# A change to a kernel

A Trainium2 kernel in Tile for eight cores. Each change is traced through the code before it is run; then its result is given, and at the end why.

## The inputs

From the reference program:

~~~python
kernel_name = 'mk_adaln_ffn_d1_seqx_r4_3d3f42'
~~~

The reference program's inputs, by name, type and shape, before any split over the cores:

~~~text
x: bfloat16 [64, 64, 256]
cond_256: bfloat16 [64, 64]
L0_cond_rms_w: bfloat16 [256]
L0_cond_wg_W: bfloat16 [256, 8]
L0_cond_wg_b: bfloat16 [8]
L0_cond_gg_W: bfloat16 [64, 8]
L0_cond_gg_b: bfloat16 [8]
L0_cond_W1: bfloat16 [8, 256, 512]
L0_cond_b1: bfloat16 [8, 512]
L0_cond_W2: bfloat16 [8, 512, 512]
L0_cond_b2: bfloat16 [8, 512]
L0_cond_W3: bfloat16 [8, 512, 256]
L0_cond_b3: bfloat16 [8, 256]
L0_ffn_weight: bfloat16 [256, 256]
L0_ffn_bias: bfloat16 [256]
~~~

## The kernel

This version passes the check below.

~~~python
from concourse import bass, mybir
from concourse.libnrt import PhysicalAddress, get_dma_mask_from_physical, logical_to_physical_core_id
F32 = mybir.dt.float32
BF16 = mybir.dt.bfloat16
FP16 = mybir.dt.float16
U32 = mybir.dt.uint32
I32 = mybir.dt.int32
ACT = mybir.ActivationFunctionType
OP = mybir.AluOpType
AX = mybir.AxisListType
ENG = mybir.EngineType
GROUPS = [list(range(8))]
MAGIC = 1536.0
CAP = 256
CHUNK = 128
def input_shard_spec():
    ax = ("core_a", "core_b", "hbm")
    return {"x": (ax, None, None), "cond_256": (ax, None)}
def kernel(tc, ins, outs):
    nc = tc.nc
    out = outs[0]
    x, cond = ins["x"], ins["cond_256"]
    E = 8
    V, S, T, G, D = nc.vector, nc.scalar, nc.tensor, nc.gpsimd, nc.sync
    with (
        tc.sbuf_pool(name="const", bufs=1) as const,
        tc.sbuf_pool(name="act", bufs=2) as actp,
        tc.psum_pool(name="pacc", bufs=1) as pacc,
        tc.psum_pool(name="ps", bufs=6) as ps,
    ):
        def ptile(shape, dt, name):
            return ps.tile(shape, dt, name=name, tag="ps")
        xk = const.tile([128, 4, 256], BF16, name="xk")
        wg = const.tile([128, 2, 8], BF16, name="wg")
        rw = const.tile([128, 2], BF16, name="rw")
        condb = const.tile([8, 64], BF16, name="condb")
        gg = const.tile([66, 8], BF16, name="gg")
        b12 = const.tile([16, 512], BF16, name="b12")
        b3b = const.tile([8, 256], BF16, name="b3b")
        fw = const.tile([128, 2, 256], BF16, name="fw")
        fb = const.tile([128, 256], BF16, name="fb")
        W1a = const.tile([128, E, 2, 512], BF16, name="W1a")
        W2a = const.tile([128, E, 4, 512], BF16, name="W2a")
        W3a = const.tile([128, E, 4, 256], BF16, name="W3a")
        W1s, W2s, W3s = ([w[:, e] for e in range(E)] for w in (W1a, W2a, W3a))
        def load_expert(e):
            D.dma_start(out=W1s[e], in_=ins["L0_cond_W1"][e].rearrange("(p c) m -> p c m", c=2))
            D.dma_start(out=W2s[e], in_=ins["L0_cond_W2"][e].rearrange("(p c) m -> p c m", c=4))
            D.dma_start(out=W3s[e], in_=ins["L0_cond_W3"][e].rearrange("(p c) m -> p c m", c=4))
        with tc.manual_schedule(engines={ENG.SP}):
            D.dma_start(out=xk[:], in_=x[:, :, :].rearrange("b s h -> (b s) h").rearrange("(p t) h -> p t h", t=4))
            D.dma_start(out=wg[:], in_=ins["L0_cond_wg_W"][:, :].rearrange("(p c) e -> p c e", c=2))
            D.dma_start(out=rw[:], in_=ins["L0_cond_rms_w"][:].rearrange("(p c) -> p c", c=2))
            D.dma_start(out=condb[:], in_=cond[:, :])
            D.dma_start(out=gg[0:64, :], in_=ins["L0_cond_gg_W"][:, :])
            D.dma_start(out=b12[0:8, :], in_=ins["L0_cond_b1"][:, :])
            D.dma_start(out=b12[8:16, :], in_=ins["L0_cond_b2"][:, :])
            load_expert(0)
            D.dma_start(out=b3b[:], in_=ins["L0_cond_b3"][:, :])
            for e in range(1, E):
                load_expert(e)
                if e == 2:
                    D.dma_start(out=fw[:], in_=ins["L0_ffn_weight"][:, :].rearrange("(c p) k -> p c k", p=128))
                    D.dma_start(out=fb[:], in_=ins["L0_ffn_bias"][:].unsqueeze(0).broadcast_to([128, 256]))
        ident = const.tile([128, 128], BF16, name="ident")
        tri = const.tile([128, 128], BF16, name="tri")
        onesb = const.tile([128, 128], BF16, name="onesb")
        ones128 = const.tile([128, 128], F32, name="ones128")
        iot8 = const.tile([128, 4, 8], F32, name="iot8")
        iota512 = const.tile([128, 512], FP16, name="iota512")
        R = const.tile([128, 4, 8, 2], FP16, name="R")
        h2s = [const.tile([128, 4, CAP], BF16, name=f"h2_{i}") for i in range(2)]
        ys = [const.tile([128, 2, 256], BF16, name=f"y_{i}") for i in range(2)]
        eps = const.tile([128, 1], F32, name="eps")
        condT = const.tile([66, 8, 16], BF16, name="condT")
        identf = const.tile([128, 128], F32, name="identf")
        xb = const.tile([128, 4, 256], F32, name="xb")
        one1 = const.tile([1, 1], I32, name="one1")
        magic = const.tile([128, 1], F32, name="magic")
        negm = const.tile([1, 128], FP16, name="negm")
        pwarm = ptile([128, 128], F32, "pwarm")
        def warm(n):
            for _ in range(n):
                T.matmul(pwarm[:], lhsT=onesb[:], rhs=onesb[:], start=True, stop=True, skip_group_check=True)
        with tc.manual_schedule(engines={ENG.Pool, ENG.DVE, ENG.Activation, ENG.PE}):
            S.preload_act_table_set("natural_log_exp_and_others")
            G.memset(ident[:], 0.0)
            G.affine_select(out=ident[:], in_=ident[:], compare_op=OP.not_equal, fill=1.0, base=0,
                            pattern=[[-1, 128]], channel_multiplier=1)
            G.dma_start(out=gg[64:65, :], in_=ins["L0_cond_gg_b"][:].unsqueeze(0))
            G.dma_start(out=gg[65:66, :], in_=ins["L0_cond_wg_b"][:].unsqueeze(0))
            wgf = const.tile([128, 2, 8], F32, name="wgf")
            wghl = const.tile([128, 2, 16], BF16, name="wghl")
            G.tensor_tensor(wgf[:], wg[:], rw[:].unsqueeze(2).broadcast_to([128, 2, 8]), op=OP.mult)
            G.tensor_copy(wghl[:, :, 0:8], wgf[:])
            G.tensor_tensor(wghl[:, :, 8:16], wgf[:], wghl[:, :, 0:8], op=OP.subtract)
            G.memset(tri[:], 0.0)
            G.affine_select(out=tri[:], in_=tri[:], compare_op=OP.is_ge, fill=1.0, base=0,
                            pattern=[[-1, 128]], channel_multiplier=1)
            G.iota(iot8[:], pattern=[[0, 4], [1, 8]], base=0, channel_multiplier=0, allow_small_or_imprecise_dtypes=True)
            G.iota(iota512[:], pattern=[[1, 512]], base=1, channel_multiplier=0, allow_small_or_imprecise_dtypes=True)
            G.iota(R[:, :, :, 0], pattern=[[128, 4], [0, 8]], base=1, channel_multiplier=1, allow_small_or_imprecise_dtypes=True)
            V.memset(onesb[:], 1.0)
            V.memset(one1[:], 1)
            V.memset(eps[:], 1e-6)
            V.memset(magic[:], MAGIC)
            V.memset(negm[:], -MAGIC)
            V.memset(condT[64:66, :, :], 1.0)
            warm(22)
            for t_ in h2s + ys:
                V.memset(t_[:], 0.0)
            V.memset(ones128[:], 1.0)
            V.tensor_scalar(identf[:], ident[:], 1.0 / 127.0, None, op0=OP.mult)
            ssq = const.tile([128, 4], F32, name="ssq")
            junk = const.tile([128, 256], F32, name="junk")
            junk2 = const.tile([128, 256], F32, name="junk2")
            for t in range(2):
                S.activation(junk[:], xk[:, t, :], ACT.Square, accum_out=ssq[:, t:t + 1])
            for t in range(2, 4):
                V.scalar_tensor_tensor(junk2[:], xk[:, t, :], 1.0, xk[:, t, :], op0=OP.mult, op1=OP.mult, accum_out=ssq[:, t:t + 1])
            pts = [ptile([128, 512], BF16, "pst") for _ in range(2)]
            for c in range(2):
                for t in range(4):
                    T.transpose(pts[c][:, t * 128:(t + 1) * 128], xk[:, t, c::2], ident[:])
            pc = ptile([64, 8], BF16, "pc")
            warm(2)
            xT = const.tile([128, 2, 512], BF16, name="xT")
            for c in range(2):
                V.tensor_copy(xT[:, c, :], pts[c][:])
            rstd = const.tile([128, 4], F32, name="rstd")
            S.activation(rstd[:], ssq[:], ACT.Ln, bias=eps[:], scale=1.0 / 256.0)
            S.activation(rstd[:], rstd[:], ACT.Exp, scale=-0.5)
            pl = ptile([128, 4, 8], F32, "pl")
            for c in range(2):
                for t in range(4):
                    for h in range(2):
                        T.matmul(pl[:, t, :], lhsT=xT[:, c, t * 128:(t + 1) * 128], rhs=wghl[:, c, h * 8:h * 8 + 8],
                                 start=(t == 0 and c == 0 and h == 0), stop=(c == 1 and h == 1), skip_group_check=True)
                if c == 0:
                    warm(1)
                    T.transpose(pc[:], condb[:], ident[0:8, 0:8])
                    V.tensor_copy(condT[0:64, :, :], pc[:].unsqueeze(2).broadcast_to([64, 8, 16]))
            warm(2)
            pg = ptile([128, 8], F32, "pg")
            T.matmul(pg[:], lhsT=condT[:].rearrange("p a b -> p (a b)"), rhs=gg[:], start=True, stop=True)
            gen = const.tile([128, 8], F32, name="gen")
            S.copy(gen[:], pg[:])
            warm(2)
            pbb = ptile([128, 4, 16], BF16, "pbb")
            for c in range(4):
                T.transpose(pbb[:, c, :], b12[:, c::4], ident[0:16, 0:16])
            bb = const.tile([128, 4, 16], F32, name="bb")
            S.copy(bb[:], pbb[:])
            warm(21)
            lg = const.tile([128, 4, 8], F32, name="lg")
            for t in range(4):
                V.scalar_tensor_tensor(lg[:, t, :], pl[:, t, :], rstd[:, t:t + 1], gen[:], op0=OP.mult, op1=OP.add)
            top = const.tile([128, 4, 8], F32, name="top")
            topi = const.tile([128, 4, 8], U32, name="topi")
            for t in range(4):
                V.max(top[:, t, :], lg[:, t, :])
            for t in range(4):
                V.max_index(topi[:, t, :], top[:, t, :], lg[:, t, :])
            m0 = const.tile([128, 4, 8], F32, name="m0")
            m1 = const.tile([128, 4, 8], F32, name="m1")
            V.tensor_tensor(m0[:], iot8[:], topi[:, :, 0:1].broadcast_to([128, 4, 8]), op=OP.is_equal)
            V.tensor_tensor(m1[:], iot8[:], topi[:, :, 1:2].broadcast_to([128, 4, 8]), op=OP.is_equal)
            M = const.tile([128, 4, 8], BF16, name="M")
            V.tensor_tensor(M[:], m0[:], m1[:], op=OP.add)
            pp = ptile([128, 5, 8], F32, "pp")
            T.matmul(pp[:, 0:4, :], lhsT=tri[:], rhs=M[:], start=True, stop=False, skip_group_check=True)
            for k in range(4):
                nb = 4 - k
                T.matmul(pp[:, k + 1:5, :], lhsT=onesb[:], rhs=M[:, k:k + 1, :].broadcast_to([128, nb, 8]),
                         start=False, stop=(k == 3), skip_group_check=True)
            ex = const.tile([128, 4, 8], F32, name="ex")
            V.tensor_tensor(ex[:], top[:], top[:, :, 0:1].broadcast_to([128, 4, 8]), op=OP.subtract)
            S.activation(ex[:], ex[:], ACT.Exp)
            cnt = const.tile([1, 33], I32, name="cnt")
            late = const.tile([128, 4, 8], BF16, name="late")
            gt = const.tile([1, 8], F32, name="gt")
            nall = const.tile([1, 8], F32, name="nall")
            V.tensor_scalar(cnt[:, 0:8], pp[0:1, 4, :], 1.0, float(CAP), op0=OP.max, op1=OP.min)
            posm = const.tile([128, 4, 8], F32, name="posm")
            V.scalar_tensor_tensor(posm[:], pp[:, 0:4, :], 1.0, M[:], op0=OP.add, op1=OP.mult)
            V.tensor_scalar(late[:], pp[:, 0:4, :], 128.0, None, op0=OP.is_ge)
            warm(8)
            pn = ptile([1, 8], F32, "pn")
            V.tensor_copy(nall[:], pp[0:1, 4, :])
            G.tensor_scalar(gt[:], nall[:], 128.0, None, op0=OP.is_gt)
            G.tensor_scalar(cnt[:, 9:17], gt[:], 255.0, 1.0, op0=OP.mult, op1=OP.add)
        why = "counts of a 0/1 mask over 512 tokens, clamped above"
        _, (one_v,) = nc.values_load_multi_w_load_instructions(
            one1[0:1, 0:1], engines=[ENG.PE, ENG.Activation, ENG.DVE], min_val=1, max_val=1,
            skip_runtime_bounds_check_because="a constant")
        def shapes(eng, vals, base, mk):
            regs = [eng.shape_register(base + e) for e in range(E)]
            for h in range(2):
                eng.move_shape(regs[4 * h:4 * h + 4], [mk(v) for v in vals[4 * h:4 * h + 4]])
            return regs
        one = lambda v: [(1, v), (1, one_v), (1, one_v), (1, one_v)]
        back = lambda v: [(-1, v), (1, one_v), (1, one_v), (1, one_v)]
        two = lambda v: [(1, v), (CAP, 2), (1, one_v), (1, one_v)]
        pct = ptile([8, 512], BF16, "pct")
        cwT = const.tile([8, 512], BF16, name="cwT")
        cT = [pacc.tile([128, 512], F32, name=f"cT{hc}") for hc in range(2)]
        P = [None] * E
        xg = [None] * E
        gs = [None] * E
        pt_ = [None] * E
        tws = [None] * E
        def gen_P(e, *tts):
            if not tts or tts[0] == 0:
                P[e] = actp.tile([128, 4, CAP], BF16, name="P", bufs=3)
            for tt in tts or range(4):
                V.tensor_scalar(P[e][:, tt, :], iota512[:, 0:CAP], posm[:, tt, e:e + 1], None, op0=OP.is_equal)
        def gather(e):
            g = gs[e] = ptile([128, 2, CAP], F32, "g")
            for hc in range(2):
                for tt in range(4):
                    T.matmul(g[:, hc, :].shape_from_register(peA[e]), lhsT=xk[:, tt, hc::2],
                             rhs=P[e][:, tt, :].shape_from_register(peA[e]), start=(tt == 0), stop=(tt == 3))
        def gather_evac(e):
            g = gs[e]
            xg[e] = actp.tile([128, 2, CAP], BF16, name="xg")
            if e == 0:
                S.activation(xg[e][:, 0, :].shape_from_register(acA[e]), g[:, 0, :].shape_from_register(acA[e]), ACT.Copy)
                V.tensor_copy(xg[e][:, 1, :].shape_from_register(dvA[e]), g[:, 1, :].shape_from_register(dvA[e]))
            else:
                S.activation(xg[e][:].shape_from_register(acG[e]), g[:].shape_from_register(acG[e]), ACT.Copy)
        def tokw(e):
            tw = ptile([128, 2, 2], F32, "tw")
            for j in range(2):
                for tt in range(4):
                    T.matmul(tw[:, j, :], lhsT=P[e][:, tt, j * 128:(j + 1) * 128], rhs=R[:, tt, e, :],
                             start=(tt == 0), stop=(tt == 3))
            tws[e] = actp.tile([128, 2, 2], F32, name="tws")
            V.tensor_copy(tws[e][:], tw[:])
        def gen_PT(e):
            pt_[e] = actp.tile([128, 2, 512], BF16, name="ptw", bufs=3)
            V.tensor_scalar(pt_[e][:, 0, :], iota512[:], tws[e][:, 0, 0:1], tws[e][:, 0, 1:2], op0=OP.is_equal, op1=OP.mult)
            V.tensor_scalar(pt_[e][:, 1, ::-1].shape_from_register(dvC[e]), iota512[:, ::-1].shape_from_register(dvC[e]),
                            tws[e][:, 1, 0:1], tws[e][:, 1, 1:2], op0=OP.is_equal, op1=OP.mult)
        def evac_relu(e, dst, src, bias, m):
            if m % 2 == 0:
                S.activation(dst.shape_from_register(acA[e]), src.shape_from_register(acA[e]), ACT.Relu, bias=bias)
            else:
                V.tensor_scalar(dst.shape_from_register(dvA[e]), src.shape_from_register(dvA[e]), bias, 0.0, op0=OP.add, op1=OP.max)
        def l1(e, mid=None):
            h1 = actp.tile([128, 4, CAP], BF16, name="h1")
            for m in range(4):
                p1 = ptile([128, CAP], F32, "p1")
                for c in range(2):
                    T.matmul(p1[:].shape_from_register(peA[e]), lhsT=W1s[e][:, c, m::4],
                             rhs=xg[e][:, c, :].shape_from_register(peA[e]), start=(c == 0), stop=(c == 1))
                evac_relu(e, h1[:, m, :], p1[:], bb[:, m, e:e + 1], m)
                if mid and m == 1:
                    mid()
            return h1
        def l2(e, h1):
            h2 = h2s[e % 2]
            for m in range(4):
                p2 = ptile([128, CAP], F32, "p2")
                for c in range(4):
                    T.matmul(p2[:].shape_from_register(peA[e]), lhsT=W2s[e][:, c, m::4],
                             rhs=h1[:, c, :].shape_from_register(peA[e]), start=(c == 0), stop=(c == 3))
                evac_relu(e, h2[:, m, :], p2[:], bb[:, m, 8 + e:9 + e], m)
            return h2
        def l3(e, h2):
            y = ys[e % 2]
            for j in range(2):
                py = ptile([128, 256], F32, "py")
                for c in range(4):
                    o_, r_ = py[:], W3s[e][:, c, :]
                    if j:
                        o_, r_ = o_.shape_from_register(peL[e]), r_.shape_from_register(peL[e])
                    T.matmul(o_, lhsT=h2[:, c, j * 128:(j + 1) * 128], rhs=r_, start=(c == 0), stop=(c == 3))
                if j:
                    V.tensor_copy(y[:, j, :].shape_from_register(dvL[e]), py[:].shape_from_register(dvL[e]))
                else:
                    S.copy(y[:, j, :], py[:])
        def l3_last(e, h2):
            y = ys[e % 2]
            for hc in range(2):
                cs = slice(hc * 128, hc * 128 + 128)
                for j in range(2):
                    py = ptile([128, 128], F32, "py")
                    for c in range(4):
                        T.matmul(py[:], lhsT=h2[:, c, j * 128:(j + 1) * 128], rhs=W3s[e][:, c, cs], start=(c == 0), stop=(c == 3))
                    (V.tensor_copy if j else S.copy)(y[:, j, cs], py[:])
        def combine_half(e, hc):
            y = ys[e % 2]
            for j in range(2):
                o_ = cT[hc][:, ::-1] if j else cT[hc][:]
                reg = (peC1 if j else peC0)[e]
                T.matmul(o_.shape_from_register(reg), lhsT=y[:, j, hc * 128:(hc + 1) * 128],
                         rhs=(pt_[e][:, j, ::-1] if j else pt_[e][:, j, :]).shape_from_register(reg), start=False,
                         stop=(e == E - 1 and j == 1), skip_group_check=True)
        def combine(e):
            for hc in range(2):
                combine_half(e, hc)
        fabs = const.tile([128, 2], F32, name="fabs")
        wsc = const.tile([128, 1], F32, name="wsc")
        thr = const.tile([128, 2], F32, name="thr")
        qpos = const.tile([128, 2, 256], BF16, name="qpos")
        qw = const.tile([128, 2, 256], BF16, name="qw")
        qwT = const.tile([128, 2, 256], FP16, name="qwT")
        csum = const.tile([1, 256], FP16, name="csum")
        ones16 = const.tile([128, 1], FP16, name="ones16")
        def ffn_w(e):
            if e == 1:
                V.memset(ones16[:], 1.0)
            if e in (1, 2):
                V.tensor_reduce(fabs[:, e - 1:e], fw[:, e - 1, :], AX.X, OP.add, apply_absolute_value=True)
            if e == 3:
                pw = ptile([128, 2], F32, "pw")
                T.matmul(pw[:], lhsT=ones128[:], rhs=fabs[:], start=True, stop=True)
                V.tensor_reduce(wsc[:], pw[:], AX.X, OP.add)
                V.tensor_scalar(wsc[:], wsc[:], 1.0 / 65536.0, None, op0=OP.mult)
                V.tensor_scalar(thr[:, 0:1], wsc[:], 0.5, None, op0=OP.mult)
                V.tensor_scalar(thr[:, 1:2], wsc[:], -0.5, None, op0=OP.mult)
                V.tensor_scalar(qpos[:], fw[:], thr[:, 1:2], None, op0=OP.is_lt)
            if e in (4, 5):
                V.scalar_tensor_tensor(qw[:, e - 4, :], fw[:, e - 4, :], thr[:, 0:1], qpos[:, e - 4, :], op0=OP.is_gt, op1=OP.subtract)
            if e == 6:
                for c in range(2):
                    pq = ptile([128, 256], BF16, "pq")
                    for oc in range(2):
                        T.transpose(pq[:, oc * 128:(oc + 1) * 128], qw[:, oc, c * 128:(c + 1) * 128], ident[:])
                    S.copy(qwT[:, c, :], pq[:])
            if e == 7:
                pcs = ptile([1, 256], F32, "pcs")
                for c in range(2):
                    T.matmul(pcs[:], lhsT=ones16[:], rhs=qwT[:, c, :], start=(c == 0), stop=(c == 1))
                S.copy(csum[:], pcs[:])
        am = const.tile([128, 2], F32, name="am")
        Po = const.tile([128, 4, CHUNK], BF16, name="Po")
        xo = const.tile([128, 2, CHUNK], BF16, name="xo")
        two_ = const.tile([128, 2], F32, name="two_")
        pto = const.tile([128, 512], BF16, name="pto")
        ho = [const.tile([128, 4, CHUNK], BF16, name=f"ho{i}") for i in range(2)]
        yo = const.tile([128, 256], BF16, name="yo")
        W1o = const.tile([128, 2, 512], BF16, name="W1o")
        W2o = const.tile([128, 4, 512], BF16, name="W2o")
        W3o = const.tile([128, 4, 256], BF16, name="W3o")
        pose = const.tile([128, 4], F32, name="pose")
        Re = const.tile([128, 4, 2], FP16, name="Re")
        be = const.tile([128, 4, 2], F32, name="be")
        order = const.tile([1, 8], F32, name="order")
        todo = const.tile([1, 16], I32, name="todo")
        many = const.tile([1, 1], I32, name="many")
        pos2 = const.tile([128, 4, 16], F32, name="pos2")
        def overflow_chunk(k):
            _, (ek,) = nc.values_load_multi_w_load_instructions(
                todo[0:1, bass.ds(k + 8, 1)], engines=[ENG.DVE], min_val=0, max_val=7, skip_runtime_bounds_check_because="three bits")
            _, (rk,) = nc.values_load_multi_w_load_instructions(
                todo[0:1, bass.ds(k, 1)], engines=[ENG.DVE], min_val=0, max_val=15, skip_runtime_bounds_check_because="four bits")
            es = bass.ds(ek, 1)
            V.tensor_copy(pose[:], pos2[:, :, bass.ds(rk, 1)].rearrange("p t a -> p (t a)"))
            for tt in range(4):
                V.tensor_scalar(Po[:, tt, :], iota512[:, 256:256 + CHUNK], pose[:, tt:tt + 1], None, op0=OP.is_equal)
            V.tensor_copy(W1o[:], W1a[:, es].rearrange("p a c m -> p (a c) m"))
            V.tensor_copy(Re[:], R[:, :, es, :].rearrange("p t a k -> p t (a k)"))
            V.tensor_copy(be[:, :, 0:1], bb[:, :, es])
            V.tensor_copy(be[:, :, 1:2], bb[:, :, bass.ds(ek + 8, 1)])
            po_ = ptile([128, 2, CHUNK], F32, "po_")
            for hc in range(2):
                for tt in range(4):
                    T.matmul(po_[:, hc, :], lhsT=xk[:, tt, hc::2], rhs=Po[:, tt, :], start=(tt == 0), stop=(tt == 3), skip_group_check=True)
            S.copy(xo[:], po_[:])
            V.tensor_copy(W2o[:], W2a[:, es].rearrange("p a c m -> p (a c) m"))
            pt2 = ptile([128, 2], F32, "pt2")
            for tt in range(4):
                T.matmul(pt2[:], lhsT=Po[:, tt, :], rhs=Re[:, tt, :], start=(tt == 0), stop=(tt == 3))
            V.tensor_copy(two_[:], pt2[:])
            V.tensor_scalar(pto[:], iota512[:], two_[:, 0:1], two_[:, 1:2], op0=OP.is_equal, op1=OP.mult)
            V.tensor_copy(W3o[:], W3a[:, es].rearrange("p a c m -> p (a c) m"))
            for i, (src, dst, nk, W) in enumerate(((xo, ho[0], 2, W1o), (ho[0], ho[1], 4, W2o))):
                for m in range(4):
                    pm = ptile([128, CHUNK], F32, "pm")
                    for c in range(nk):
                        T.matmul(pm[:], lhsT=W[:, c, m::4], rhs=src[:, c, :], start=(c == 0), stop=(c == nk - 1))
                    S.activation(dst[:, m, :], pm[:], ACT.Relu, bias=be[:, m, i:i + 1])
            py = ptile([128, 256], F32, "pyo")
            for c in range(4):
                T.matmul(py[:], lhsT=ho[1][:, c, :], rhs=W3o[:, c, :], start=(c == 0), stop=(c == 3))
            S.copy(yo[:], py[:])
            for hc in range(2):
                T.matmul(cT[hc][:], lhsT=yo[:, hc * 128:(hc + 1) * 128], rhs=pto[:], start=False, stop=True, skip_group_check=True)
        def overflow():
            ranked = const.tile([1, 16], F32, name="ranked")
            over = const.tile([1, 16], F32, name="over")
            with tc.If(most > CAP):
                V.scalar_tensor_tensor(ranked[:, 0:8], nall[:], 16.0, iot8[0:1, 0, :], op0=OP.mult, op1=OP.add)
                V.tensor_scalar(ranked[:, 8:16], ranked[:, 0:8], 8.0 - 16.0 * CHUNK, None, op0=OP.add)
                V.tensor_scalar(over[:], ranked[:], 16.0 * CAP + 15.5, None, op0=OP.is_gt)
                with nc.allow_low_precision(reason="a count up to 16"):
                    V.tensor_reduce(many[:], over[:], AX.X, OP.add)
                V.max(order[:], ranked[:])
                V.tensor_copy(todo[:, 8:16], order[:])
                V.tensor_scalar(todo[:, 0:8], todo[:, 8:16], 15, None, op0=OP.bitwise_and)
                V.tensor_scalar(todo[:, 8:16], todo[:, 8:16], 7, None, op0=OP.bitwise_and)
                V.tensor_copy(pos2[:, :, 0:8], posm[:])
                V.tensor_scalar(pos2[:, :, 8:16], posm[:], -float(CHUNK), None, op0=OP.add)
                n_over = nc.values_load(many[0:1, 0:1], engines=[ENG.PE, ENG.Activation, ENG.DVE, ENG.Pool, ENG.SP],
                                        min_val=0, max_val=8, skip_runtime_bounds_check_because="512 tokens have 1024 places")
                with tc.For_i(0, n_over, 1, hint_engines=()) as k:
                    overflow_chunk(k)
        den = const.tile([128, 4], F32, name="den")
        pw2 = const.tile([128, 4, 2], F32, name="pw2")
        cwbf = const.tile([128, 4, 8], BF16, name="cwbf")
        sums = const.tile([128, 4, 4], F32, name="sums")
        with tc.manual_schedule(engines={ENG.DVE, ENG.Activation, ENG.PE, ENG.Pool}):
            _, n_e = nc.values_load_multi_w_load_instructions(
                cnt[0:1, 0:8], engines=[ENG.PE, ENG.Activation], min_val=1, max_val=CAP, skip_runtime_bounds_check_because=why)
            peA = shapes(T, n_e, 0, one)
            acA = shapes(S, n_e, 0, one)
            for tt in range(4):
                T.matmul(pn[:], lhsT=onesb[:, 0:1], rhs=late[:, tt, :], start=(tt == 0), stop=(tt == 3))
            gen_P(0)
            V.tensor_scalar(cnt[:, 17:25], pn[:], 1.0, None, op0=OP.max)
            V.tensor_scalar(cnt[:, 25:33], pn[:], -1.0, 512.0, op0=OP.mult, op1=OP.add)
            G.tensor_tensor(sums[:, :, 0:4], ex[:, :, 0:4], ex[:, :, 4:8], op=OP.add)
            G.tensor_tensor(sums[:, :, 0:2], sums[:, :, 0:2], sums[:, :, 2:4], op=OP.add)
            G.tensor_tensor(den[:].unsqueeze(2), sums[:, :, 0:1], sums[:, :, 1:2], op=OP.add)
            V.reciprocal(den[:], den[:])
            G.tensor_tensor(pw2[:], ex[:, :, 0:2], den[:].unsqueeze(2).broadcast_to([128, 4, 2]), op=OP.mult)
            G.tensor_tensor(m0[:], m0[:], pw2[:, :, 0:1].broadcast_to([128, 4, 8]), op=OP.mult)
            G.tensor_tensor(m1[:], m1[:], pw2[:, :, 1:2].broadcast_to([128, 4, 8]), op=OP.mult)
            G.tensor_tensor(R[:, :, :, 1], m0[:], m1[:], op=OP.add)
            G.tensor_tensor(cwbf[:], m0[:], m1[:], op=OP.add)
            V.tensor_reduce(cnt[:, 8:9], nall[:], AX.X, OP.max)
            gather(0)
            gen_P(1, 0)
            _, n_d = nc.values_load_multi_w_load_instructions(
                cnt[0:1, 0:8], engines=[ENG.DVE], min_val=1, max_val=CAP, skip_runtime_bounds_check_because=why)
            dvA = shapes(V, n_d, 0, one)
            gather_evac(0)
            _, vals = nc.values_load_multi_w_load_instructions(
                cnt[0:1, 8:33], engines=[ENG.PE, ENG.Activation, ENG.DVE, ENG.Pool, ENG.SP], min_val=1, max_val=512,
                skip_runtime_bounds_check_because=why)
            most = vals[0]
            warm(6)
            gen_P(1, 1, 2)
            h1 = l1(0, mid=lambda: gen_P(1, 3))
            peL = shapes(T, vals[1:9], 8, one)
            acG = shapes(S, n_e, 8, two)
            dvL = shapes(V, vals[1:9], 8, one)
            gather(1)
            gather_evac(1)
            peC1 = shapes(T, vals[9:17], 24, back)
            dvC = shapes(V, vals[9:17], 16, back)
            tokw(0)
            tokw(1)
            h2 = l2(0, h1)
            gen_P(2)
            peC0 = shapes(T, vals[17:25], 16, one)
            l3(0, h2)
            for e in range(1, E - 1):
                h1 = l1(e)
                if e == 1:
                    gen_PT(0)
                    for t in range(4):
                        T.transpose(pct[:, t * 128:(t + 1) * 128], cwbf[:, t, :], ident[:])
                    S.copy(cwT[:], pct[:])
                gather(e + 1)
                gather_evac(e + 1)
                h2 = l2(e, h1)
                if e == 1:
                    gen_PT(1)
                tokw(e + 1)
                if e + 2 < E:
                    gen_P(e + 2)
                if e == 1:
                    for hc in range(2):
                        T.matmul(cT[hc][:], lhsT=b3b[:, hc * 128:(hc + 1) * 128], rhs=cwT[:], start=True, stop=False, skip_group_check=True)
                ffn_w(e)
                combine(e - 1)
                gen_PT(e + 1)
                l3(e, h2)
            h1 = l1(E - 1)
        overflow()
        with tc.manual_schedule(engines={ENG.DVE, ENG.Activation, ENG.PE}):
            h2 = l2(E - 1, h1)
            ffn_w(E - 1)
            combine(E - 2)
            l3_last(E - 1, h2)
            for hc in range(2):
                combine_half(E - 1, hc)
                V.tensor_reduce(am[:, hc:hc + 1], cT[hc][:], AX.X, OP.max, apply_absolute_value=True)
            pwarm2 = ptile([128, 128], F32, "pwarm2")
            def warm2(n):
                for _ in range(n):
                    T.matmul(pwarm2[:], lhsT=onesb[:], rhs=onesb[:], start=True, stop=True, skip_group_check=True)
            warm2(9)
        G.tensor_tensor(xb[:], xk[:], fb[:].unsqueeze(1).broadcast_to([128, 4, 256]), op=OP.add)
        amx = const.tile([128, 1], F32, name="amx")
        ga = const.tile([128, 8], F32, name="ga")
        isc = const.tile([128, 1], F32, name="isc")
        inv = const.tile([128, 1], F32, name="inv")
        sc = const.tile([128, 1], F32, name="sc")
        spans = (slice(0, 128), slice(128, 256), slice(256, 512))
        q1 = [[const.tile([128, 256], FP16, name=f"q1_{c}{h}") for h in range(3)] for c in range(2)]
        q1c = [[const.tile([128, 256], FP16, name=f"q1c_{c}{h}") for h in range(3)] for c in range(2)]
        o = [const.tile([128, 256], BF16, name=f"o{t}") for t in range(4)]
        every = const.tile([128, 4, 8, 256], BF16, name="every")
        with tc.manual_schedule(engines={ENG.PE, ENG.DVE, ENG.Activation}):
            pmx = ptile([128, 2, 128], F32, "pmx")
            for hc in range(2):
                T.matmul(pmx[:, hc, :], lhsT=am[:, hc:hc + 1].broadcast_to([128, 128]), rhs=identf[:], start=True, stop=True)
                if hc == 0:
                    warm2(4)
            V.tensor_reduce(amx[:], pmx[:], AX.XY, OP.max)
            po = [ptile([128, 256], F32, "po") for _ in range(4)]
            for t in range(4):
                T.matmul(po[t][:], lhsT=negm[:], rhs=csum[:], start=True, stop=False)
            warm2(18)
        with tc.collective(replica_groups=GROUPS, shared_outs=[ga[:]], sems=1) as cc:
            (recv,) = cc.sems
            inc = cc.remote_dma_broadcast_einops(ga[:], amx[:], remote_sem=recv, repeat="R p f -> S p (R f)")
            cc.wait_inc(recv, inc, acquire=[ga[:]])
        with tc.manual_schedule(engines={ENG.PE, ENG.DVE, ENG.Activation, ENG.Pool}):
            V.tensor_reduce(isc[:], ga[:], AX.X, OP.max)
            V.reciprocal(inv[:], isc[:])
            def quant(c, h):
                w = spans[h].stop - spans[h].start
                if c == 0 and h < 2:
                    V.tensor_scalar(q1[c][h][:, 0:w], cT[c][:, spans[h]], inv[:], MAGIC, op0=OP.mult, op1=OP.add)
                else:
                    S.activation(q1[c][h][:, 0:w], cT[c][:, spans[h]], ACT.Identity, bias=magic[:], scale=inv[:])
            def clamp(c, h):
                w = spans[h].stop - spans[h].start
                V.tensor_scalar(q1c[c][h][:, 0:w], q1[c][h][:, 0:w], MAGIC - 128.0, MAGIC + 127.0, op0=OP.max, op1=OP.min)
            def ffn(t):
                h, off = (t, 0) if t < 2 else (2, (t - 2) * 128)
                for c in range(2):
                    T.matmul(po[t][:], lhsT=q1c[c][h][:, off:off + 128], rhs=qwT[:, c, :], start=False, stop=(c == 1))
            def store(t):
                V.scalar_tensor_tensor(o[t][:], po[t][:], sc[:], xb[:, t, :], op0=OP.mult, op1=OP.add)
            for c, h in ((0, 0), (1, 0), (0, 1), (1, 1), (1, 2), (0, 2)):
                quant(c, h)
                if (c, h) == (0, 1):
                    V.tensor_tensor(sc[:], isc[:], wsc[:], op=OP.mult)
                if h < 2:
                    clamp(c, h)
                if c == 1 and h < 2:
                    ffn(h)
            store(0)
            clamp(1, 2)
            clamp(0, 2)
            for t in (2, 3):
                ffn(t)
            for t in (1, 2, 3):
                store(t)
        rows = out[:, :, :].rearrange("b s h -> (b s h)").rearrange("(r p t f) -> t p r f", r=8, p=128, t=4)
        with tc.collective(replica_groups=GROUPS, shared_outs=[every[:]], sems=8) as cc:
            for arm in tc.SwitchCoreId([ENG.Pool, ENG.SP, ENG.Activation], n=256):
                rank = arm.logical % 8
                phys = [logical_to_physical_core_id(arm.logical % 128 - rank + r, arm.node_id_4, trn_type="TRN2") for r in range(8)]
                masks = [get_dma_mask_from_physical(p, phys[0]) for p in phys]
                count = [bin(m).count("1") for m in masks]
                if rank:
                    to = PhysicalAddress.from_phys(phys[0])
                    for t in range(4):
                        cc.remote_dma(every[:, t, rank, :], o[t][:], remote_sem=cc.sems[t if rank >= 4 else 4 + t],
                                      pid=to.pnc, routing_id=to.rid, dma_engine_mask=masks[rank])
                else:
                    cc.wait_entry_barrier(synchronizes=[every[:]])
                    for t in range(4):
                        cc.wait_inc(cc.sems[t], sum(count[4:]), acquire=[every[:, t, 4:8, :]])
                    for t in range(4):
                        cc.wait_inc(cc.sems[4 + t], sum(count[1:4]), acquire=[every[:, t, 1:4, :]])
                    def own(t):
                        S.dma_start(out=rows[t][:, 0, :], in_=o[t][:])
                    def put(t, lo, hi):
                        D.dma_start(out=rows[t][:, lo:hi, :], in_=every[:, t, lo:hi, :])
                    for t in range(4):
                        own(t)
                    put(0, 1, 4)
                    put(1, 1, 4)
                    put(0, 4, 8)
                    put(2, 1, 4)
                    put(1, 4, 8)
                    put(3, 1, 4)
                    for t in range(2, 4):
                        put(t, 4, 8)
~~~

## The check

Each version is built for the chip and then run in the instruction-level simulator with its race detector on. The run must end, and the outputs must be finite and agree with the reference within bounds. A version can fail by a data race, a semaphore race, a deadlock, NaN or inf, wrong values, a read of memory that it has not written, or a refusal by the build. The simulator fills memory that was never written with NaN and refuses most reads of bytes that still belong to an earlier tile. Tile gives a tile its slot at its first write; tiles of one tag take their slots in the order in which the code first writes them, while other ready work may be reordered; a deadlock over slots is found when the kernel is built.

## Change 1, to the kernel above

~~~diff
--- before.py
+++ after.py
@@ -106,7 +106,7 @@
             V.memset(magic[:], MAGIC)
             V.memset(negm[:], -MAGIC)
             V.memset(condT[64:66, :, :], 1.0)
-            warm(22)
+            warm(13)
             for t_ in h2s + ys:
                 V.memset(t_[:], 0.0)
             V.memset(ones128[:], 1.0)
@@ -122,14 +122,18 @@
             for c in range(2):
                 for t in range(4):
                     T.transpose(pts[c][:, t * 128:(t + 1) * 128], xk[:, t, c::2], ident[:])
+            warm(2)
             pc = ptile([64, 8], BF16, "pc")
-            warm(2)
+            T.transpose(pc[:], condb[:], ident[0:8, 0:8])
+            S.copy(condT[0:64, :, :], pc[:].unsqueeze(2).broadcast_to([64, 8, 16]))
             xT = const.tile([128, 2, 512], BF16, name="xT")
             for c in range(2):
                 V.tensor_copy(xT[:, c, :], pts[c][:])
             rstd = const.tile([128, 4], F32, name="rstd")
             S.activation(rstd[:], ssq[:], ACT.Ln, bias=eps[:], scale=1.0 / 256.0)
             S.activation(rstd[:], rstd[:], ACT.Exp, scale=-0.5)
+            warm(5)
+            pg = ptile([128, 8], F32, "pg")
             pl = ptile([128, 4, 8], F32, "pl")
             for c in range(2):
                 for t in range(4):
@@ -137,12 +141,7 @@
                         T.matmul(pl[:, t, :], lhsT=xT[:, c, t * 128:(t + 1) * 128], rhs=wghl[:, c, h * 8:h * 8 + 8],
                                  start=(t == 0 and c == 0 and h == 0), stop=(c == 1 and h == 1), skip_group_check=True)
                 if c == 0:
-                    warm(1)
-                    T.transpose(pc[:], condb[:], ident[0:8, 0:8])
-                    V.tensor_copy(condT[0:64, :, :], pc[:].unsqueeze(2).broadcast_to([64, 8, 16]))
-            warm(2)
-            pg = ptile([128, 8], F32, "pg")
-            T.matmul(pg[:], lhsT=condT[:].rearrange("p a b -> p (a b)"), rhs=gg[:], start=True, stop=True)
+                    T.matmul(pg[:], lhsT=condT[:].rearrange("p a b -> p (a b)"), rhs=gg[:], start=True, stop=True)
             gen = const.tile([128, 8], F32, name="gen")
             S.copy(gen[:], pg[:])
             warm(2)
@@ -183,8 +182,6 @@
             V.tensor_scalar(cnt[:, 0:8], pp[0:1, 4, :], 1.0, float(CAP), op0=OP.max, op1=OP.min)
             posm = const.tile([128, 4, 8], F32, name="posm")
             V.scalar_tensor_tensor(posm[:], pp[:, 0:4, :], 1.0, M[:], op0=OP.add, op1=OP.mult)
-            V.tensor_scalar(late[:], pp[:, 0:4, :], 128.0, None, op0=OP.is_ge)
-            warm(8)
             pn = ptile([1, 8], F32, "pn")
             V.tensor_copy(nall[:], pp[0:1, 4, :])
             G.tensor_scalar(gt[:], nall[:], 128.0, None, op0=OP.is_gt)
@@ -224,8 +221,8 @@
             g = gs[e]
             xg[e] = actp.tile([128, 2, CAP], BF16, name="xg")
             if e == 0:
-                S.activation(xg[e][:, 0, :].shape_from_register(acA[e]), g[:, 0, :].shape_from_register(acA[e]), ACT.Copy)
-                V.tensor_copy(xg[e][:, 1, :].shape_from_register(dvA[e]), g[:, 1, :].shape_from_register(dvA[e]))
+                for hc in range(2):
+                    S.activation(xg[e][:, hc, :].shape_from_register(acA[e]), g[:, hc, :].shape_from_register(acA[e]), ACT.Copy)
             else:
                 S.activation(xg[e][:].shape_from_register(acG[e]), g[:].shape_from_register(acG[e]), ACT.Copy)
         def tokw(e):
@@ -292,7 +289,7 @@
             y = ys[e % 2]
             for j in range(2):
                 o_ = cT[hc][:, ::-1] if j else cT[hc][:]
-                reg = (peC1 if j else peC0)[e]
+                reg = T.shape_register((24 if j else 16) + e)
                 T.matmul(o_.shape_from_register(reg), lhsT=y[:, j, hc * 128:(hc + 1) * 128],
                          rhs=(pt_[e][:, j, ::-1] if j else pt_[e][:, j, :]).shape_from_register(reg), start=False,
                          stop=(e == E - 1 and j == 1), skip_group_check=True)
@@ -415,9 +412,12 @@
                 cnt[0:1, 0:8], engines=[ENG.PE, ENG.Activation], min_val=1, max_val=CAP, skip_runtime_bounds_check_because=why)
             peA = shapes(T, n_e, 0, one)
             acA = shapes(S, n_e, 0, one)
+            warm(8)
+            gen_P(0, 0, 1)
+            V.tensor_scalar(late[:], pp[:, 0:4, :], 128.0, None, op0=OP.is_ge)
+            gen_P(0, 2, 3)
             for tt in range(4):
                 T.matmul(pn[:], lhsT=onesb[:, 0:1], rhs=late[:, tt, :], start=(tt == 0), stop=(tt == 3))
-            gen_P(0)
             V.tensor_scalar(cnt[:, 17:25], pn[:], 1.0, None, op0=OP.max)
             V.tensor_scalar(cnt[:, 25:33], pn[:], -1.0, 512.0, op0=OP.mult, op1=OP.add)
             G.tensor_tensor(sums[:, :, 0:4], ex[:, :, 0:4], ex[:, :, 4:8], op=OP.add)
@@ -448,13 +448,11 @@
             dvL = shapes(V, vals[1:9], 8, one)
             gather(1)
             gather_evac(1)
-            peC1 = shapes(T, vals[9:17], 24, back)
             dvC = shapes(V, vals[9:17], 16, back)
             tokw(0)
             tokw(1)
             h2 = l2(0, h1)
             gen_P(2)
-            peC0 = shapes(T, vals[17:25], 16, one)
             l3(0, h2)
             for e in range(1, E - 1):
                 h1 = l1(e)
@@ -465,7 +463,11 @@
                     S.copy(cwT[:], pct[:])
                 gather(e + 1)
                 gather_evac(e + 1)
+                if e == 1:
+                    peC1 = shapes(T, vals[9:17], 24, back)
                 h2 = l2(e, h1)
+                if e == 1:
+                    peC0 = shapes(T, vals[17:25], 16, one)
                 if e == 1:
                     gen_PT(1)
                 tokw(e + 1)
~~~

### Trace

**Step 1, hunks in order.**
- `warm(22)` becomes `warm(13)`. It touches PE and the `pwarm` bank.
- The `pc` transpose moves ahead of the `xT` copies, and its evacuation moves from V to S. It touches `condT[0:64]` and tag `ps`. `warm(5)` is added, and `pg = ptile(...)` now stands before `pl`.
- The `pg` matmul moves between the c=0 and c=1 halves of `pl`. It touches `condT`, `gg` and the `pg` bank.
- The `late` write and `warm(8)` leave the first block.
- `gather_evac(0)` does both halves on S with `acA[0]`.
- `combine_half` takes `T.shape_register((24 if j else 16) + e)`.
- In the second block, `warm(8)`, `gen_P(0, 0, 1)`, `late`, `gen_P(0, 2, 3)` now precede the `pn` matmuls.
- `peC1` and `peC0` are filled inside the e==1 trip, around `l2(1)`.

**Step 2, slots of tag `ps` (6) in the prologue.** First writes in PE order are now pwarm, pst0, pst1, pc, pl, pg, pbb, pp. The early `pg = ptile` call takes nothing, because `pl` is still written first. Six slots are full after `pg`, so `pbb` needs one freed. pst0 is freed by `V.tensor_copy(xT[:, 0, :], pts[0][:])`. That copy waits only for the pst transposes, which PE issues earlier. `pp` is next and needs pst1, pc or pg. pst1 ends with the second `xT` copy, pc with the S copy and pg with `S.copy(gen...)`, none of which waits for `pp`. Could `pn`, and `g` after it, then be stuck? `pl` ends at the `lg` operations and pbb at `S.copy(bb...)`, both before `M` exists. At the `pn` matmul only pwarm need be live. No slot cycle.

**Step 3, the cross-engine waits around `pc`.** S now runs: Square t=0, Square t=1, condT copy, Ln, Exp, gen, bb. The condT copy waits for PE's transpose of `condb`. PE reaches it after 8 transposes of `xk` and `warm(2)`, which need `xk`, `ident` and `onesb` only. `condb` is the fourth SP load and waits for nothing from S. Ln waits for V's two `ssq` columns, issued earlier on V. Then `pl` needs `xT` from V and `wghl` from G, and neither depends on Ln. V does `lg` after rstd and gen. Every edge points backwards in program order, so there is no cycle.

**Step 4, is the S copy legal and complete?** `S.copy(condT[0:64, :, :], pc[:].unsqueeze(2).broadcast_to([64, 8, 16]))` reads bf16 from PSUM. The Trainium skill's PSUM page allows ScalarE reads of any dtype at element alignment. The destination is SBUF, starting at partition 0, shape 64x8x16 on both sides. The transpose of [8, 64] fills all [64, 8] of `pc`: 8 elements, an even unit-step run, so the paired 2-byte writes land in place. Rows 64:66 come from `V.memset(condT[64:66, :, :], 1.0)`, which is earlier. So all 66 rows have writers before the `pg` matmul. `gg` has rows 0:64 by SP, and 64 and 65 by the two G DMAs, also earlier. Closed.

**Step 5, does `pg` disturb the open group in `pl`?** `pl` opens with start at t=0, c=0, h=0. Columns for t=1..3 find clear bits and overwrite, and c=1 accumulates. Between the halves, `pg` is written with `start=True`. A start clears bits over its own 2 KiB bank. `pl` and `pg` are two live tiles and PSUM tiles are padded to a bank, so `pl`'s bits stand. The passing code put `pc`'s transpose, which also clears, at this place; that is another bank too. S reads `pg` while PE writes `pl` c=1 in a different bank, so there is no collision.

**Step 6, `late` in the second block.** V's order is cnt, posm, nall, then P[0] tiles 0 and 1, `late`, P[0] tiles 2 and 3. `late` reads `pp[:, 0:4, :]`, so `pp` simply lives longer. The readers of `late` are the four `pn` matmuls, traced after it. Had they stood before it, they would have read NaN; the printed order has `V.tensor_scalar(late[:]...)` above the loop. `gen_P(0, 0, 1)` has `tts[0] == 0` and allocates. `gen_P(0, 2, 3)` has `tts[0] == 2` and keeps the tile, so four `tt` planes are filled before `gather(0)`.
V waits on nothing of PE there, since `pp` is finished. PE's `pn` waits on `late`, then V's `cnt[:, 17:25]` waits on `pn`. No loop. Column `cnt[0:8]` is already written for the first PE and ACT load. `cnt` 9:17 comes from G, 17:33 from V and 8 from the reduce, all before the wide load.

**Step 7, `warm(8)` after `shapes`.** It writes `pwarm`, whose last use remains `warm(6)` later, so the slot is still its own. The operand `onesb` is set.

**Step 8, `gather_evac(0)`.** hc=0 and hc=1 are copied on S with `acA[0]`, filled from `n_e`. `dvA[0]` came from the same `cnt[0:1, 0:8]` words, so the element count is the same. `l1(0)` reads `xg[0][:, c, :]` by `peA[0]`, again the same count, so no unwritten column enters. `dvA` is still made before `l1(0)` uses it in `evac_relu`. S alone now reads the `g` bank, after the gather matmuls.

**Step 9, shape registers of the combine.** Could a combine run before its registers are filled? The first call is `combine(e - 1)` at e=1. The PE order in that trip is: l1(1), pct transposes, gather(2), move_shape to 24..31, l2(1), move_shape to 16..23, tokw(2), bias matmuls, combine(0). j=0 uses register 16 and j=1 uses 24, both filled. A middle trip, e=4, uses 19 and 27. The last calls use 22 and 30, then 23 and 31, after `overflow()`. PE's other sets are 0..7 and 8..15, so nothing overwrites these. `shapes` itself names registers as `eng.shape_register(base + e)`, so base 24 matches `back`, for the reversed j=1 view, and base 16 matches `one`. The swap would matter, and it is right.

Whether a second `shape_register` call with the same number makes an equal handle is not printed. Nothing shown ties the moved values to a particular handle. The block schedules PE manually, so PE issue order keeps the moves ahead.

**Step 10, life of the PE values.** `vals[9:17]` and `vals[17:25]` live on PE until trip e=1 instead of `l2(0)`. The peak number of PE values is at the wide load, where all 25 exist together in both versions. `vals[0]` lives to the overflow branch anyway. `dvC` on V is still moved before `gen_PT(0)`. `peL` is still before `l3(0)`.

**Step 11, slots in the main loop.** `move_shape` allocates no tile. The first-write orders of p1, g, p2, tw, py and pct are untouched, as are P (3 slots), xg, tws and ptw. The shorter warm run has no reader.

**Step 12, weighing.** No fault was found. The riskiest new access is the fresh handle `T.shape_register((24 if j else 16) + e)` in `combine_half`. It is closed by `peC1 = shapes(T, vals[9:17], 24, back)` and `peC0 = shapes(T, vals[17:25], 16, one)` standing ahead of `combine(e - 1)` in trip 1. The second risk, `late`, is closed by its place above the `pn` loop. What remains open is builder handling of repeated handles. The forecast is a pass.

Verdict before the run: it passes the check (chance of passing: 87 in 100).

### Result

The version passed the check.

## Why change 1 passed

A near version read memory that it had not written, or went out of bounds:

~~~text
concourse.bass_interp.WorkerFailure: Worker process crashed during simulation: 1 (exit code 1), 2 (exit code 1), 3 (exit code 1), 4 (exit code 1), 5 (exit code 1), 6 (exit code 1), 7 (exit code 1), 8 (exit code 1)
Worker 1 raised RuntimeError: Attempt to read data for sbuf tensor late_335 (id: 53) accessed memory that's uninitialized
(The other workers' errors are in this exception's `raised`, and on stderr.)
~~~

From that version to this one:

~~~diff
--- before.py
+++ after.py
@@ -414,9 +414,9 @@
             acA = shapes(S, n_e, 0, one)
             warm(8)
-            for tt in range(4):
-                T.matmul(pn[:], lhsT=onesb[:, 0:1], rhs=late[:, tt, :], start=(tt == 0), stop=(tt == 3))
             gen_P(0, 0, 1)
             V.tensor_scalar(late[:], pp[:, 0:4, :], 128.0, None, op0=OP.is_ge)
             gen_P(0, 2, 3)
+            for tt in range(4):
+                T.matmul(pn[:], lhsT=onesb[:, 0:1], rhs=late[:, tt, :], start=(tt == 0), stop=(tt == 3))
             V.tensor_scalar(cnt[:, 17:25], pn[:], 1.0, None, op0=OP.max)
             V.tensor_scalar(cnt[:, 25:33], pn[:], -1.0, 512.0, op0=OP.mult, op1=OP.add)
~~~

The easiest place to break was the mask `late`. The change takes `V.tensor_scalar(late[:], pp[:, 0:4, :], 128.0, None, op0=OP.is_ge)` out of the first manual block and puts it in the second, the block where the `pn` matmuls take `rhs=late[:, tt, :]`. The deciding rule comes from the code and the message: dependencies follow traced order, so a read is ordered after a write only if the write is traced first. Here the write stands between `gen_P(0, 0, 1)` and `gen_P(0, 2, 3)`, with the `for tt in range(4)` loop below both. All of `late` therefore has a writer before PE reads it.

The near version had that loop just after `warm(8)`, above the write. `late` has no other writer, and its run stopped with "Attempt to read data for sbuf tensor late_335 ... uninitialized". The two versions differ only in where the loop stands, so its place is what the failure turned on.

The split of `gen_P(0)` is also sound. The call starting at 0 allocates `P[0]`, the call starting at 2 reuses it, and `gather(0)` comes after all four planes. `pp` stays live until `late` has read it, and no tile waiting for a `ps` slot precedes that read.

On a chip. No chip run of this version is shown, and a pass in the simulator leaves that open.

The trace in hindsight. The forecast was right. Step 6 decided it, by finding the `late` write above the `pn` loop. One clause there is false: "they would have read NaN". With that order the simulator refused the read of `late_335` as uninitialized. Step 10 says the PE values live on "instead of `l2(0)`"; that holds for `peC0` only, since `peC1` was filled before `l2(0)`. The slot order of step 2, the registers 16 to 31 of step 9 and the 25 values of step 10 recount correctly. The pass settles, for this build and simulator, the open doubt of steps 9 and 12 about calling `T.shape_register` again with the same number.

To carry over. When a mask's producer moves from one scheduled block into a later one, check that its write is still traced above every consumer, since a read traced first gets no dependency on it.
